# A change to a kernel

A Trainium2 kernel in Tile for eight cores. Each change is traced through the code before it is run; then its result is given, and at the end why.

## The inputs

From the reference program:

~~~python
kernel_name = 'mk_adaln_d1_jaxref_r4_85f897'
~~~

The reference program's inputs, by name, type and shape, before any split over the cores:

~~~text
L0_attn_x: bfloat16 [1, 2048, 1024]
L0_attn_Wq: bfloat16 [1024, 1024]
L0_attn_Wk: bfloat16 [1024, 256]
L0_attn_Wv: bfloat16 [1024, 256]
L0_attn_Wo: bfloat16 [1024, 1024]
L0_ffn_route_w: bfloat16 [8, 1024]
L0_ffn_A: bfloat16 [8, 16, 1024]
L0_ffn_Bw: bfloat16 [8, 1024, 16]
L0_c: bfloat16 [1, 1024]
L0_wmod: bfloat16 [1024, 6144]
~~~

## The kernel

This version passes the check below.

~~~python
from contextlib import ExitStack
import numpy as np
import concourse.bass as bass
from concourse import mybir
F32 = mybir.dt.float32
BF = mybir.dt.bfloat16
FP16 = mybir.dt.float16
U32 = mybir.dt.uint32
ACT = mybir.ActivationFunctionType
ALU = mybir.AluOpType
AX = mybir.AxisListType
ET = mybir.EngineType
PSUM = bass.MemoryType.PSUM
GROUPS = [list(range(8))]
MESH = ("core_a", "core_b", "hbm")
SCALE = 1.0 / float(np.sqrt(32.0))
STAND = 3.3 / (0.7978845608 * 32.0)
NC = 8
CT = 256
TK = 32
def input_shard_spec():
    return {
        "L0_attn_Wq": (None, MESH),
        "L0_attn_Wk": (None, MESH),
        "L0_attn_Wv": (None, MESH),
    }
def _tables():
    import ml_dtypes
    bf = ml_dtypes.bfloat16
    inv = (1.0 / 500000.0 ** (np.arange(0, 32, 2, dtype=np.float32) / 32)).astype(np.float32)
    fr = np.outer(np.arange(2048, dtype=np.float32), inv).astype(np.float32)
    c, s = np.cos(fr), np.sin(fr)
    cc = np.concatenate([c, c], 1).reshape(16, 128, 32).transpose(1, 0, 2)
    ss = np.concatenate([s, s], 1).reshape(16, 128, 32).transpose(1, 0, 2)
    rope = np.stack([cc, ss], 2).reshape(128, 16 * 2 * 32).astype(np.float16)
    eye = np.eye(128, dtype=np.float32)
    i = np.arange(128)
    pm = 0.25 * np.concatenate([i[:, None] // 4 == i[None, :] // 4, i[:, None] % 32 == i[None, :] % 32], 1)
    pm = np.ascontiguousarray(pm).astype(np.float32)
    iota = np.tile(np.arange(8, dtype=np.float32), (128, 1))
    f32c = np.ascontiguousarray(np.concatenate([eye, iota], 1)).astype(np.float32)
    qm = np.where(i[None, :] > i[:, None], -1e30, 0.0)
    dm = np.zeros((128, 4, 128), np.float32)
    for j in range(2):
        for t in range(64):
            dm[64 * j + t, 0, t] = 1.0
            dm[64 * j + t, 1, 64 + t] = 1.0
            dm[64 * j + t, 2, :t] = -1e30
            dm[64 * j + t, 3, :64 + t] = -1e30
    bfc = np.concatenate([dm.reshape(128, 512), eye, qm], 1).astype(bf)
    return dict(rope=rope, pm=pm, f32c=f32c, bfc=bfc, eyeh=eye.astype(np.float16))
def kernel(tc, ins, outs):
    nc = tc.nc
    tb = {k: nc.inline_tensor(v, name="k_" + k) for k, v in _tables().items()}
    with ExitStack() as st:
        _body(tc, nc, ins, outs[0], tb, st)
def _after(tc, inst, dep):
    tc.add_manual_dep(inst.ins, dep.ins.name, mybir.DependencyInfo(
        mybir.DependencyClass.Sync, mybir.DependencyReason.DATA), reason="order")
def _body(tc, nc, ins, out, tb, st):
    x = ins["L0_attn_x"]
    cst = st.enter_context(tc.sbuf_pool(name="cst", bufs=1))
    big = st.enter_context(tc.sbuf_pool(name="big", bufs=1))
    wk = st.enter_context(tc.sbuf_pool(name="wk", bufs=3))
    ppool = st.enter_context(tc.sbuf_pool(name="pp", bufs=6))
    ps_s = st.enter_context(tc.tile_pool(name="ps_s", bufs=2, space=PSUM))
    ps_v = st.enter_context(tc.tile_pool(name="ps_v", bufs=1, space=PSUM))
    ps_m = st.enter_context(tc.tile_pool(name="ps_m", bufs=2, space=PSUM))
    def mm(shape, dt, name):
        return ps_m.tile(shape, dt, tag="mm", name=name)
    hold = [0]
    def take():
        while hold[0] >= 99:
            yield -1
        hold[0] += 1
    def free():
        hold[0] -= 1
    startup = ExitStack()
    startup.enter_context(tc.manual_schedule(engines={ET.PE, ET.Activation, ET.DVE, ET.Pool, ET.SP}))
    nc.scalar.preload_act_table_set("natural_log_exp_and_others")
    pid = nc.sync.partition_id()
    cb_ = cst.tile([128, 8], BF, name="c_in")
    nc.scalar.dma_start(out=cb_[:], in_=ins["L0_c"][0, :].rearrange("(p k) -> p k", k=8))
    pmt = cst.tile([128, 2, 128], F32, name="pmt")
    nc.scalar.dma_start(out=pmt[:].rearrange("p a b -> p (a b)"), in_=tb["pm"][:, :])
    idh = cst.tile([128, 128], FP16, name="idh")
    nc.scalar.dma_start(out=idh[:], in_=tb["eyeh"][:, :])
    wm = big.tile([128, 6, 8, 128], BF, name="wm")
    wmv = ins["L0_wmod"].rearrange("(p k) (m c) -> p k m c", k=8, m=6)
    def load_wm(m):
        return nc.sync.dma_start(out=wm[:, m], in_=wmv[:, :, m, bass.ds(pid * 128, 128)])
    xo = big.tile([128, NC, 256], BF, name="xo")
    xv = x[0].rearrange("(c s) (h d) -> h s c d", c=NC, h=4)
    xa = big.tile([128, NC, 256], BF, name="xa")
    xav = x[0].rearrange("(c r t) (h f) -> r (t h) c f", c=NC, r=8, h=4)
    def load_xa(a, b):
        return nc.sync.dma_start(out=xa[:, a:b, :], in_=xav[bass.ds(pid, 1), :, a:b, :].rearrange("o p c f -> (o p) c f"))
    load_xa(0, 1)
    load_wm(1)
    load_wm(0)
    wqkv = big.tile([128, 8, 192], BF, name="wqkv")
    nc.sync.dma_start(out=wqkv[:, :, 0:128], in_=ins["L0_attn_Wq"].rearrange("(k p) n -> p k n", p=128))
    nc.sync.dma_start(out=wqkv[:, :, 128:160], in_=ins["L0_attn_Wk"].rearrange("(k p) n -> p k n", p=128))
    nc.sync.dma_start(out=wqkv[:, :, 160:192], in_=ins["L0_attn_Wv"].rearrange("(k p) n -> p k n", p=128))
    rope = cst.tile([128, 16, 2, 32], FP16, name="rope")
    nc.sync.dma_start(out=rope[:].rearrange("p t a d -> p (t a d)"), in_=tb["rope"][:, :])
    fc = cst.tile([128, 136], F32, name="fc")
    bfc = cst.tile([128, 768], BF, name="bfc")
    nc.sync.dma_start(out=bfc[:], in_=tb["bfc"][:, :])
    def late0(dep):
        _after(tc, load_xa(1, 4), dep)
        _after(tc, nc.sync.dma_start(out=fc[:], in_=tb["f32c"][:, :]), dep)
        _after(tc, load_xa(4, 8), dep)
    eyef, iota8 = fc[:, 0:128], fc[:, 128:136]
    dm = bfc[:, 0:512].rearrange("p (a b) -> p a b", a=4)
    idb, qmask = bfc[:, 512:640], bfc[:, 640:768]
    wo = big.tile([128, 8, 1024], BF, name="wo")
    an = big.tile([128, 1024], BF, name="an")
    rn = big.tile([8, 1024], BF, name="rn")
    bwn = big.tile([128, 8, 8, 16], BF, name="bwn")
    def late1(dep):
        for m in (2, 4, 3, 5):
            _after(tc, load_wm(m), dep)
        _after(tc, nc.sync.dma_start(out=an[:], in_=ins["L0_ffn_A"].rearrange("e r d -> (e r) d")), dep)
        _after(tc, nc.sync.dma_start(out=rn[:], in_=ins["L0_ffn_route_w"][:, :]), dep)
    def late2(dep):
        for h in range(4):
            _after(tc, nc.sync.dma_start(out=xo[32 * h:32 * h + 32, :, :], in_=xv[h, bass.ds(pid * TK, TK), :, :]), dep)
        wov = ins["L0_attn_Wo"].rearrange("(k p) n -> p k n", p=128)
        bwv = ins["L0_ffn_Bw"].rearrange("e (j p) r -> p e j r", p=128)
        for k in range(8):
            _after(tc, nc.sync.dma_start(out=bwn[:, k], in_=bwv[:, k]), dep)
        for k in range(8):
            _after(tc, nc.sync.dma_start(out=wo[:, k], in_=wov[:, k]), dep)
    q4s = [big.tile([128, 2, 4, 64], FP16, name=f"q4_{c}") for c in range(NC)]
    k4s = [big.tile([128, 2, 2, 64], FP16, name=f"k4_{c}") for c in range(NC)]
    V = big.tile([128, 16, 33], BF, name="V")
    ones = cst.tile([128, 128], F32, name="ones")
    onesh = cst.tile([128, 128], FP16, name="onesh")
    half = cst.tile([128, 2], F32, name="half")
    Lst = cst.tile([128, NC, 8], F32, name="Lst")
    nc.gpsimd.memset(half[:, 0:1], -0.5)
    nc.gpsimd.memset(half[:, 1:2], 0.5)
    nc.gpsimd.memset(onesh[:], 0.0)
    nc.gpsimd.memset(onesh[0:1, :], 1.0)
    wb = cst.tile([128, 192], FP16, name="wb")
    nc.gpsimd.memset(wb[:], 0.0)
    ab = cst.tile([128, 144], FP16, name="ab")
    nc.gpsimd.memset(ab[:], 0.0)
    nc.gpsimd.memset(V[:, :, 32:33], 1.0)
    nc.gpsimd.memset(ones[:], 1.0)
    def init_qk(c):
        nc.gpsimd.memset(q4s[c][:, :, :, 32:64], 0.0)
        nc.gpsimd.memset(k4s[c][:, :, :, 32:33], 1.0)
        nc.gpsimd.memset(k4s[c][:, :, :, 33:64], 0.0)
    kT = big.tile([128, 2048], FP16, name="kT")
    for c in range(NC):
        init_qk(c)
    scs = cst.tile([128, 8, 3], BF, name="scs")
    def silu_c():
        cf = cst.tile([128, 8], F32, name="cf")
        nc.vector.tensor_copy(cf[:], cb_[:])
        ce = cst.tile([128, 8], F32, name="ce")
        nc.scalar.activation(ce[:], cf[:], ACT.Exp, scale=-1.0)
        yield
        nc.vector.tensor_scalar(ce[:], ce[:], 1.0, None, op0=ALU.add)
        nc.vector.reciprocal(ce[:], ce[:])
        nc.vector.tensor_tensor(cf[:], cf[:], ce[:], op=ALU.mult)
        res = cst.tile([128, 8], F32, name="res")
        nc.vector.tensor_copy(scs[:, :, 0], cf[:])
        nc.vector.tensor_tensor(res[:], cf[:], scs[:, :, 0], op=ALU.subtract)
        yield
        nc.vector.tensor_copy(scs[:, :, 1], res[:])
        nc.vector.tensor_tensor(res[:], res[:], scs[:, :, 1], op=ALU.subtract)
        nc.vector.tensor_copy(scs[:, :, 2], res[:])
        yield
    def mods(ms, tag, out_m):
        n = len(ms)
        pm = mm([128, n, 3], F32, "pm" + tag)
        for i, m in enumerate(ms):
            for k in range(8):
                nc.tensor.matmul(pm[:, i, :], lhsT=wm[:, m, k, :], rhs=scs[:, k, :],
                                 start=(k == 0), stop=(k == 7))
        if tag == "a":
            yield
        mod1 = cst.tile([128, n], F32, name="mod1" + tag)
        red = nc.vector.tensor_reduce(mod1[:], pm[:], axis=AX.X, op=ALU.add)
        if tag == "a":
            late0(red)
        mod = cst.tile([128, 8, n], F32, name="mod" + tag)
        with tc.collective(replica_groups=GROUPS, shared_outs=[mod[:]], sems=1, stream="m" + tag) as cc:
            (recv,) = cc.sems
            inc = cc.remote_dma_broadcast_einops(mod[:], mod1[:], remote_sem=recv, repeat="R p f -> S p R f")
            cc.wait_inc(recv, inc, acquire=[mod[:]])
        out_m.update({m: mod[:, :, i] for i, m in enumerate(ms)})
        yield 0
    def ln_stats(srcs, tag, w):
        n = len(srcs)
        st6 = wk.tile([128, n, 6], F32, tag="st6" + tag, name="st6" + tag)
        mv = wk.tile([128, 2, n], F32, tag="mv" + tag, name="mv" + tag)
        for i, src in enumerate(srcs):
            nc.vector.bn_stats(st6[:, i, :], src)
            nc.vector.bn_aggr(mv[:, :, i], st6[:, i, :])
        return mv
    def ln_mean(mv, tag, w):
        n = mv.shape[2]
        pl = mm([128, 2, n], F32, "pl")
        nc.tensor.matmul(pl[:].rearrange("p a n -> p (a n)"), lhsT=pmt[:, w, :], rhs=mv[:].rearrange("p a n -> p (a n)"),
                         start=True, stop=True)
        ms = wk.tile([128, 2, n], F32, tag="ms" + tag, name="ms" + tag)
        nc.vector.tensor_copy(ms[:], pl[:])
        d = wk.tile([128, n], F32, tag="d" + tag, name="d" + tag)
        nc.vector.tensor_tensor(d[:], mv[:, 0, :], ms[:, 0, :], op=ALU.subtract)
        nc.vector.tensor_tensor(d[:], d[:], d[:], op=ALU.mult)
        return ms, d
    def ln_rstd(ms, d, tag, w):
        n = d.shape[1]
        pl2 = mm([128, n], F32, "pl2")
        nc.tensor.matmul(pl2[:], lhsT=pmt[:, w, :], rhs=d[:], start=True, stop=True)
        rs = wk.tile([128, n], F32, tag="rs" + tag, name="rs" + tag)
        nc.vector.scalar_tensor_tensor(rs[:], pl2[:], 1e-5, ms[:, 1, :], op0=ALU.add, op1=ALU.add)
        nc.gpsimd.tensor_tensor(rs[:], rs[:], half[:, 0:1].to_broadcast([128, n]), op=ALU.pow)
        return rs
    def xhat(src, ms, rs, i, tag, eng=None):
        xh = wk.tile([128, 256], FP16, tag="xh" + tag, name="xh" + tag, bufs=8 if tag == "1" else 2)
        (eng or nc.vector).tensor_scalar(xh[:], src, ms[:, 0, i:i + 1], rs[:, i:i + 1], op0=ALU.subtract, op1=ALU.mult)
        return xh
    def xh_transposed(xh, dst, order, act=False):
        pt = mm([128, 2, 128], FP16, "pth")
        for k in range(2):
            nc.tensor.transpose(pt[:, k, :], xh[:, k * 128:(k + 1) * 128], idh[:])
        (nc.scalar.copy if act else nc.vector.tensor_copy)(dst.rearrange("p (h k) t -> p k h t", h=4),
                              pt[:].rearrange("p k (%s) -> p k h t" % order, h=4))
    gathered = set()
    hTg = [big.tile([128, 8, 8, TK], FP16, name=f"hTg{c}") for c in range(NC)]
    hown = [big.tile([128, 8, TK], FP16, name=f"hown{c}") for c in range(NC)]
    def send_h(c):
        g = hTg[c]
        with tc.collective(replica_groups=GROUPS, shared_outs=[g[:]], sems=1, stream=f"h{c % 2}") as cc:
            (recv,) = cc.sems
            inc = cc.remote_dma_broadcast_einops(g[:], hown[c][:], remote_sem=recv, repeat="R p k t -> S p k R t")
            cc.wait_inc(recv, inc, acquire=[g[:]])
        gathered.add(c)
    def ln1(cs, send=True):
        n = len(cs)
        t = "n%d" % n
        st6 = wk.tile([128, n, 6], F32, tag="st6" + t, name="st6" + t)
        mv = wk.tile([128, 2, n], F32, tag="mv" + t, name="mv" + t)
        for i, c in enumerate(cs):
            nc.vector.bn_stats(st6[:, i, :], xa[:, c, :])
            nc.vector.bn_aggr(mv[:, :, i], st6[:, i, :])
            yield 1
        ms, d = ln_mean(mv, t, 0)
        yield 2
        rs = ln_rstd(ms, d, t, 0)
        yield 2
        if cs[0] == 4:
            nb = wk.tile([128, n], F32, tag="nb", name="nb")
            nc.vector.scalar_tensor_tensor(nb[:], ms[:, 0, :], -1.0, rs[:], op0=ALU.mult, op1=ALU.mult)
            xhs = []
            for i, c in enumerate(cs):
                xh = wk.tile([128, 256], FP16, tag="xh1", name="xh1", bufs=8)
                nc.scalar.activation(xh[:], xa[:, c, :], ACT.Identity, scale=rs[:, i:i + 1], bias=nb[:, i:i + 1])
                xhs.append(xh)
                yield 1
        else:
            xhs = [xhat(xa[:, c, :], ms, rs, i, "1") for i, c in enumerate(cs)]
        yield 2
        for i, c in enumerate(cs):
            xh_transposed(xhs[i], hown[c][:], "t h", cs[0] == 4)
            if send:
                send_h(c)
            yield 1
    P = {}
    M2 = {}
    def prep_post():
        def gate(raw, name):
            sg = cst.tile([128, 8], F32, name=name + "_s")
            nc.vector.tensor_scalar(sg[:], raw, 0.0, 2.0, op0=ALU.is_ge, op1=ALU.mult)
            mg = cst.tile([128, 8], F32, name=name + "_m")
            nc.vector.tensor_scalar(mg[:], raw, -1.0, None, op0=ALU.mult)
            nc.vector.tensor_tensor(mg[:], mg[:], raw, op=ALU.max)
            nc.vector.tensor_scalar(mg[:], mg[:], 0.25, None, op0=ALU.max)
            nc.vector.tensor_scalar(sg[:], sg[:], -1.0, None, op0=ALU.add)
            nc.vector.tensor_tensor(mg[:], mg[:], sg[:], op=ALU.mult)
            return mg
        arr = big.tile([128, 8, 136], BF, name="arr")
        pa = mm([128, 8, 128], BF, "pa")
        for k in range(8):
            nc.tensor.transpose(pa[:, k, :], an[:, k * 128:(k + 1) * 128], idb)
        nc.scalar.copy(arr[:, :, 0:128], pa[:])
        yield 1
        pr = mm([128, 8, 8], BF, "pr")
        for k in range(8):
            nc.tensor.transpose(pr[:, k, :], rn[:, k * 128:(k + 1) * 128], idb[0:8, 0:8])
        nc.vector.tensor_copy(arr[:, :, 128:136], pr[:])
        yield 2
        ga = gate(M2[2], "ga")
        gab = big.tile([128, 256], F32, name="gab")
        yield from take()
        pg = mm([128, 256], F32, "pg")
        for h in range(4):
            dg = wk.tile([128, 2, 128], F32, tag="dg", name="dg")
            for k in range(2):
                nc.scalar.activation(dg[:, k, :], eyef, ACT.Copy, scale=ga[:, h * 2 + k:h * 2 + k + 1])
            yield 2
            nc.tensor.matmul(pg[32 * h:32 * h + 32, :], lhsT=ones[:, 0:32], rhs=dg[:].rearrange("p a b -> p (a b)"),
                             start=True, stop=True, tile_position=(0, 32 * h), skip_group_check=True)
        nc.vector.tensor_copy(gab[:], pg[:])
        free()
        yield 1
        cb1 = cst.tile([128, 8], F32, name="cb1")
        nc.vector.tensor_scalar(cb1[:], M2[4], 1.0, None, op0=ALU.add)
        sbh = cst.tile([128, 8], FP16, name="sbh")
        nc.vector.tensor_copy(sbh[:], M2[3])
        ar = big.tile([128, 8, 144], FP16, name="ar")
        rf = wk.tile([128, 8, 8], F32, tag="rf", name="rf")
        nc.vector.tensor_tensor(rf[:], arr[:, :, 128:136], cb1[:].unsqueeze(2).to_broadcast([128, 8, 8]), op=ALU.mult)
        nc.vector.tensor_copy(ar[:, :, 128:136], rf[:])
        nc.vector.tensor_tensor(ar[:, :, 136:144], rf[:], ar[:, :, 128:136], op=ALU.subtract)
        for k in range(8):
            if k % 2:
                nc.scalar.activation(ar[:, k, 0:128], arr[:, k, 0:128], ACT.Copy, scale=cb1[:, k:k + 1])
            else:
                nc.vector.tensor_scalar(ar[:, k, 0:128], arr[:, k, 0:128], cb1[:, k:k + 1], None, op0=ALU.mult)
            if k % 2 == 1:
                yield 1
        yield 1
        pb_ = mm([1, 136], F32, "pbias")
        for k in range(8):
            nc.tensor.matmul(pb_[:], lhsT=sbh[:, k:k + 1], rhs=arr[:, k, :], start=(k == 0), stop=(k == 7))
        abf = cst.tile([1, 136], F32, name="abf")
        nc.vector.tensor_copy(abf[:], pb_[:])
        nc.vector.tensor_copy(ab[0:1, 0:136], abf[:])
        nc.vector.tensor_tensor(ab[0:1, 136:144], abf[:, 128:136], ab[0:1, 128:136], op=ALU.subtract)
        yield 1
        gb = gate(M2[5], "gb")
        bwr = big.tile([128, 8, 8, 16], BF, name="bwr")
        for j in range(8):
            nc.vector.tensor_scalar(bwr[:, j], bwn[:, :, j, :], gb[:, j:j + 1], None, op0=ALU.mult)
            if j % 2 == 1:
                yield 1
        yield 2
        pb = mm([128, 8, 128], BF, "pb")
        for j in range(8):
            nc.tensor.transpose(pb[:, j, :], bwr[:, j].rearrange("p e r -> p (e r)"), idb)
        bwg = big.tile([128, 1024], BF, name="bwg")
        nc.vector.tensor_copy(bwg[:], pb[:].rearrange("p a b -> p (a b)"))
        P.update(gab=gab, ar=ar, ab=ab, bwg=bwg)
        yield 1
    qT = big.tile([128, 2, 2048], FP16, name="qT")
    wf = big.tile([128, 8, 192], FP16, name="wf")
    kap = cst.tile([128, 1], F32, name="kap")
    def fold_wqkv(M):
        ca1 = cst.tile([128, 8], F32, name="ca1")
        nc.vector.tensor_scalar(ca1[:], M[1], 1.0, None, op0=ALU.add)
        sah = cst.tile([128, 8], FP16, name="sah")
        nc.vector.tensor_copy(sah[:], M[0])
        stand_scale()
        for k in (5, 7, 6, 4, 3, 2, 1, 0):
            if k % 3 == 2:
                nc.scalar.activation(wf[:, k, :], wqkv[:, k, :], ACT.Copy, scale=ca1[:, k:k + 1])
            else:
                nc.vector.tensor_scalar(wf[:, k, :], wqkv[:, k, :], ca1[:, k:k + 1], None, op0=ALU.mult)
        yield
        pb = mm([1, 192], F32, "pbq")
        for k in range(8):
            nc.tensor.matmul(pb[:], lhsT=sah[:, k:k + 1], rhs=wqkv[:, k, :], start=(k == 0), stop=(k == 7))
        nc.vector.tensor_copy(wb[0:1, :], pb[:])
    def stand_scale():
        sq = cst.tile([128, 8, 32], F32, name="sq")
        s1 = cst.tile([128, 1], F32, name="s1")
        nc.scalar.activation(sq[:], wqkv[:, :, 128:160], ACT.Square, accum_out=s1[:])
        pk = mm([128, 1], F32, "pkap")
        nc.tensor.matmul(pk[:], lhsT=ones[:], rhs=s1[:], start=True, stop=True)
        nc.vector.tensor_copy(kap[:], pk[:])
        nc.gpsimd.tensor_tensor(kap[:], kap[:], half[:, 1:2], op=ALU.pow)
        nc.gpsimd.tensor_scalar(kap[:], kap[:], -STAND, None, op0=ALU.mult)
    def exact_block0():
        q4, k4 = q4s[0], k4s[0]
        pt = mm([128, 3, 128], FP16, "pt0")
        for p in range(2):
            nc.tensor.transpose(pt[:, p, :], q4[:, 0, 2 * p:2 * p + 2, :].rearrange("p h d -> p (h d)"), idh[:])
        nc.tensor.transpose(pt[:, 2, :], k4[:, 0].rearrange("p j d -> p (j d)"), idh[:])
        qk0 = wk.tile([128, 3, 128], FP16, tag="qk0", name="qk0")
        nc.vector.tensor_copy(qk0[:], pt[:])
        yield 1
        mx = wk.tile([128, 2, 2], F32, tag="mx", name="mx")
        s0t = ps_s.tile([128, 2, 2, CT], F32, tag="s", name="s00")
        pdd = [s0t[:, j, :, 0:128] for j in range(2)]
        for j in range(2):
            nc.tensor.matmul(pdd[j], lhsT=idb, rhs=qmask.unsqueeze(1).to_broadcast([128, 2, 128]),
                             start=True, stop=False, skip_group_check=True)
        for p in range(2):
            for j in range(2):
                nc.tensor.matmul(pdd[j][:, p, :], lhsT=qk0[64 * j:64 * j + 32, p, :],
                                 rhs=qk0[64 * j:64 * j + 32, 2, :], start=False, stop=True,
                                 tile_position=(64 * j, 0), skip_group_check=True)
        yield 1
        for j in range(2):
            nc.vector.tensor_reduce(mx[:, :, j], pdd[j], axis=AX.X, op=ALU.max)
        nc.vector.tensor_scalar(q4[:, 0, :, 32], mx[:].rearrange("p a j -> p (a j)"), -1.0, None, op0=ALU.mult)
    first_mm = {}
    def qkv(c):
        q4, k4 = q4s[c], k4s[c]
        yield from take()
        ps = mm([128, 2, 192], F32, "qkv")
        def rope_of(b0, n):
            bs = slice(b0, b0 + n)
            t0 = c * 2 + b0
            A = wk.tile([128, 2, 5, 32], FP16, tag="rA", name="rA")
            B = wk.tile([128, 2, 5, 32], FP16, tag="rB", name="rB")
            src = ps[:, bs, 0:160].rearrange("p b (h d) -> p b h d", d=32)
            nc.vector.tensor_tensor(A[:, bs], src, rope[:, t0:t0 + n, 0, :].unsqueeze(2).to_broadcast([128, n, 5, 32]), op=ALU.mult)
            nc.vector.tensor_tensor(B[:, bs], src, rope[:, t0:t0 + n, 1, :].unsqueeze(2).to_broadcast([128, n, 5, 32]), op=ALU.mult)
            nc.vector.tensor_tensor(q4[:, bs, :, 0:16], A[:, bs, 0:4, 0:16], B[:, bs, 0:4, 16:32], op=ALU.subtract)
            nc.vector.tensor_tensor(q4[:, bs, :, 16:32], A[:, bs, 0:4, 16:32], B[:, bs, 0:4, 0:16], op=ALU.add)
            def kb(t, lo):
                return t[:, bs, 4:5, lo:lo + 16].to_broadcast([128, n, 2, 16])
            nc.vector.tensor_tensor(k4[:, bs, :, 0:16], kb(A, 0), kb(B, 16), op=ALU.subtract)
            nc.vector.tensor_tensor(k4[:, bs, :, 16:32], kb(A, 16), kb(B, 0), op=ALU.add)
            (nc.scalar.copy if c < 4 else nc.vector.tensor_copy)(V[:, t0:t0 + n, 0:32], ps[:, bs, 160:192])
        def stand_of(b0, n):
            l1 = wk.tile([128, 2, 4], F32, tag="l1", name="l1")
            nc.vector.tensor_reduce(l1[:, b0:b0 + n], q4[:, b0:b0 + n, :, 0:32], axis=AX.X, op=ALU.add,
                                    apply_absolute_value=True)
            nc.vector.tensor_scalar(q4[:, b0:b0 + n, :, 32], l1[:, b0:b0 + n], kap[:, 0:1], None, op0=ALU.mult)
        for b in range(2):
            for k in range(8):
                i = nc.tensor.matmul(ps[:, b, :],
                                     lhsT=hTg[c][:, k, 4 * b:4 * b + 4, :].rearrange("p r t -> p (r t)"),
                                     rhs=wf[:, k, :], start=(k == 0), stop=False)
                if c not in first_mm:
                    first_mm[c] = i
                if c == 0 and k % 2 == 1 and k < 7:
                    yield 1
            nc.tensor.matmul(ps[:, b, :], lhsT=onesh[:], rhs=wb[:], start=False, stop=True)
            if c == 0:
                rope_of(b, 1)
                if b == 1:
                    stand_of(1, 1)
                    free()
                    yield 2
                    yield from exact_block0()
                    hold[0] += 1
            elif b == 1:
                rope_of(0, 2)
                stand_of(0, 2)
            if b == 1:
                free()
            if c == 0 or b == 1:
                yield 1
        yield 4
        pq = mm([128, 3, 256], FP16, "pq")
        for b in range(2):
            for p in range(2):
                nc.tensor.transpose(pq[:, p, b * 128:(b + 1) * 128],
                                    q4[:, b, 2 * p:2 * p + 2, :].rearrange("p h d -> p (h d)"), idh[:])
            nc.tensor.transpose(pq[:, 2, b * 128:(b + 1) * 128], k4[:, b].rearrange("p j d -> p (j d)"), idh[:])
        nc.vector.tensor_copy(kT[:, c * CT:(c + 1) * CT], pq[:, 2, :])
        (nc.scalar.copy if c < 4 else nc.vector.tensor_copy)(qT[:, :, c * CT:(c + 1) * CT], pq[:, 0:2, :])
        yield 1
    ctx = {}
    cgs = {}
    def emit_S(stp):
        c, kb = stp["k"]
        off = max(0, kb - 2 * c) * 128
        s = ps_s.tile([128, 2, 2, CT], F32, tag="s", name="s")
        diag = kb >= 2 * c
        if diag:
            for t in range(2):
                for j in range(2):
                    r = slice(64 * j, 64 * j + 64)
                    nc.tensor.matmul(s[:, j, :, off:off + 128], lhsT=dm[r, t, :],
                                     rhs=dm[r, 2 + t, :].unsqueeze(1).to_broadcast([64, 2, 128]),
                                     start=(t == 0), stop=False, tile_position=(64 * j, 0), skip_group_check=True)
        for j in range(2):
            nc.tensor.matmul(s[:, j, :, off:], lhsT=kT[64 * j:64 * j + 33, kb * 128:(kb + 1) * 128],
                             rhs=qT[64 * j:64 * j + 33, :, c * CT + off:(c + 1) * CT],
                             start=not diag, stop=True, tile_position=(64 * j, 0), skip_group_check=True)
        Pt = ppool.tile([128, 2, 2, CT], BF, tag="P", name="P")
        nc.scalar.activation(Pt[:, :, :, off:], s[:, :, :, off:], ACT.Exp, scale=SCALE)
        stp["P"] = Pt
    def emit_PV(stp):
        c, kb = stp["k"]
        if kb == 0:
            ctx[c] = [ps_v.tile([128, 2, 2, 2, 33], F32, tag=f"pv{t}", name=f"pv{t}") for t in range(2)]
        pvs = ctx[c]
        Pt = stp["P"]
        for j in range(2):
            for p in range(2):
                for b in range(max(0, kb - 2 * c), 2):
                    for t in range(2):
                        r = slice(64 * t, 64 * t + 64)
                        nc.tensor.matmul(pvs[t][:, j, p, b, :], lhsT=Pt[r, j, p, b * 128:(b + 1) * 128], rhs=V[r, kb, :],
                                         start=(kb == 0 and j == 0 and b == 0 and p == 0), stop=(kb == 2 * c + b),
                                         tile_position=(64 * t, 0), skip_group_check=True)
        if kb < 2 * c + 1:
            return
        pa = wk.tile([128, 2, 2, 2, 33], F32, tag="pva", name="pva")
        nc.vector.tensor_copy(pa[:], pvs[0][:])
        pv = wk.tile([128, 2, 2, 2, 33], F32, tag="pvs", name="pvs")
        nc.vector.tensor_tensor(pv[:], pvs[1][:], pa[:], op=ALU.add)
        ctxn = wk.tile([128, 2, 2, 2, 32], BF, tag="ctxn", name="ctxn")
        L = Lst[:, c, :].rearrange("p (j q b) -> p j q b", j=2, q=2)
        nc.gpsimd.tensor_copy(L, pv[:, :, :, :, 32])
        rc = wk.tile([128, 2, 2, 2], F32, tag="rc", name="rc")
        nc.vector.reciprocal(rc[:], pv[:, :, :, :, 32])
        for j in range(2):
            nc.vector.tensor_tensor(ctxn[:, :, :, j, :].rearrange("t b p d -> t p b d"), pv[:, j, :, :, 0:32],
                                    rc[:, j].unsqueeze(3).to_broadcast([128, 2, 2, 32]), op=ALU.mult)
        ctx[c] = ctxn
    def send_ctx(c):
        ctxn = ctx[c]
        pc = mm([128, CT], BF, "pc")
        for b in range(2):
            nc.tensor.transpose(pc[:, b * 128:(b + 1) * 128], ctxn[:, b].rearrange("p a b d -> p (a b d)"), idb)
        ctxT = wk.tile([128, 8, TK], BF, tag="ctxT", name="ctxT")
        nc.vector.tensor_copy(ctxT[:].rearrange("p s t -> p (s t)"), pc[:])
        cg = big.tile([128, 8, TK], BF, name=f"cg{c}")
        with tc.collective(replica_groups=GROUPS, shared_outs=[cg[:]], sems=1, stream=f"a{c % 2}") as cc:
            (recv,) = cc.sems
            inc = cc.remote_dma_broadcast_einops(cg[:], ctxT[:], remote_sem=recv, rearrange="R p S t -> S p R t")
            cc.wait_inc(recv, inc, acquire=[cg[:]])
        cgs[c] = cg
    def post(c):
        cg = cgs[c]
        gab, ar, ab, bwg = P["gab"], P["ar"], P["ab"], P["bwg"]
        yield from take()
        w = mm([128, 256], F32, "w")
        for r in range(8):
            for n in range(4):
                nc.tensor.matmul(w[32 * n:32 * n + 32, :], lhsT=cg[:, r, :], rhs=wo[:, r, n * 256:(n + 1) * 256],
                                 start=(r == 0), stop=(r == 7), tile_position=(0, 32 * n), skip_group_check=True)
        x1 = wk.tile([128, 256], F32, tag="x1", name="x1")
        nc.vector.tensor_tensor(x1[:], w[:], gab[:], op=ALU.mult)
        free()
        (nc.vector if c == NC - 1 else nc.gpsimd).tensor_tensor(x1[:], x1[:], xo[:, c, :], op=ALU.add)
        mv = ln_stats([x1[:]], "2", 1)
        yield 3
        ms, d = ln_mean(mv, "2", 1)
        yield 2
        rs = ln_rstd(ms, d, "2", 1)
        xh = xhat(x1[:], ms, rs, 0, "2")
        yield 3
        h2 = wk.tile([128, 8, TK], FP16, tag="h2", name="h2")
        xh_transposed(xh, h2[:], "h t")
        yield 2
        pr = mm([TK, 144], F32, "pr2")
        for k in range(8):
            nc.tensor.matmul(pr[:], lhsT=h2[:, k, :], rhs=ar[:, k, :], start=(k == 0), stop=False)
        nc.tensor.matmul(pr[:], lhsT=onesh[:, 0:TK], rhs=ab[:], start=False, stop=True)
        lg = wk.tile([TK, 16], F32, tag="lg", name="lg")
        nc.vector.tensor_copy(lg[:, 8:16], pr[:, 136:144])
        nc.vector.tensor_tensor(lg[:, 0:8], pr[:, 128:136], lg[:, 8:16], op=ALU.add)
        m8 = wk.tile([TK, 8], F32, tag="m8", name="m8")
        nc.vector.max(m8[:], lg[:, 0:8])
        i8 = wk.tile([TK, 8], U32, tag="i8", name="i8")
        nc.vector.max_index(i8[:], m8[:], lg[:, 0:8])
        ix = wk.tile([TK, 1], F32, tag="ix", name="ix")
        nc.vector.tensor_copy(ix[:], i8[:, 0:1])
        rw = wk.tile([TK, 8], F32, tag="rw", name="rw")
        nc.vector.tensor_scalar(rw[:], iota8[0:TK], ix[:, 0:1], m8[:, 0:1], op0=ALU.is_equal, op1=ALU.mult)
        wh = wk.tile([TK, 8, 16], BF, tag="wh", name="wh")
        nc.vector.tensor_tensor(wh[:], pr[:, 0:128].rearrange("p (e r) -> p e r", r=16),
                                rw[:].unsqueeze(2).to_broadcast([TK, 8, 16]), op=ALU.mult)
        yield 4
        pw = mm([128, TK], BF, "pw")
        nc.tensor.transpose(pw[:], wh[:].rearrange("p e r -> p (e r)"), idb[0:TK, 0:TK])
        whT = wk.tile([128, TK], BF, tag="whT", name="whT")
        nc.vector.tensor_copy(whT[:], pw[:])
        yield 2
        po = mm([128, 256], F32, "po")
        for n in range(4):
            nc.tensor.matmul(po[32 * n:32 * n + 32, :], lhsT=whT[:], rhs=bwg[:, n * 256:(n + 1) * 256],
                             start=True, stop=True, tile_position=(0, 32 * n), skip_group_check=True)
        x2 = wk.tile([128, 256], BF, tag="x2", name="x2")
        nc.vector.tensor_tensor(x2[:], po[:], x1[:], op=ALU.add)
        og = big.tile([128, 8, 256], BF, name=f"og{c % 4}", tag=f"og{c % 4}")
        with tc.collective(replica_groups=GROUPS, shared_outs=[og[:]], sems=1, stream=f"o{c % 2}") as cc:
            (recv,) = cc.sems
            inc = cc.remote_dma_broadcast_einops(og[:], x2[:], remote_sem=recv, repeat="R p f -> S p R f")
            cc.wait_inc(recv, inc, acquire=[og[:]])
        for h in range(4):
            eng = nc.scalar if (c == NC - 1 and h % 2) else nc.sync
            eng.dma_start(out=out[0, c * CT:(c + 1) * CT, h * 256:(h + 1) * 256].rearrange("(r t) d -> t r d", t=TK),
                          in_=og[32 * h:32 * h + 32])
        yield 1
    def run(*gens):
        for g in gens:
            for _ in g:
                pass
    l0 = ln1([0], send=False)
    l1 = ln1([1, 2, 3], send=False)
    sc = silu_c()
    M1 = {}
    mg = mods((0, 1), "a", M1)
    next(l0)
    next(sc)
    next(l0)
    next(sc)
    next(l0)
    next(sc)
    next(l0)
    next(mg)
    next(mg)
    run(l0)
    send_h(0)
    run(fold_wqkv(M1))
    junk = ps_v.tile([128, 512], F32, tag="pv0", name="junk")
    for _ in range(4):
        nc.tensor.matmul(junk[:, 0:384], lhsT=idh[:], rhs=wqkv[:, 0:2, :].rearrange("p a b -> p (a b)"),
                         start=True, stop=True)
    next(l1)
    next(l1)
    next(l1)
    q0 = qkv(0)
    for n in range(40):
        if next(q0, None) is None:
            break
        if n in (3, 5, 7, 8, 9, 10):
            next(l1)
        if n in (8, 9, 10):
            send_h(n - 7)
    run(l1)
    startup.close()
    tc.no_sync_barrier()
    steps = [dict(k=(c, kb)) for c in range(NC) for kb in range(2 * c + 2)]
    tasks = [("l4", lambda: ln1([4, 5, 6, 7])), ("q1", lambda: qkv(1)), ("mb", lambda: mods((2, 4, 3, 5), "b", M2)),
             ("q2", lambda: qkv(2)), ("q3", lambda: qkv(3)), ("q4", lambda: qkv(4)), ("pp", prep_post),
             ("q5", lambda: qkv(5)), ("p0", lambda: post(0)),
             ("p1", lambda: post(1)), ("q6", lambda: qkv(6)), ("p2", lambda: post(2)), ("p3", lambda: post(3)),
             ("q7", lambda: qkv(7)), ("p4", lambda: post(4)), ("p5", lambda: post(5)), ("p6", lambda: post(6))]
    sent = {}
    done = {"q0"}
    active = []
    LA = 2
    pe = [0.0]
    mm0 = nc.tensor.matmul
    def startable(name, i):
        if name[0] == "q":
            return int(name[1:]) in gathered
        if name[0] == "p" and name != "pp":
            return "pp" in done and sent.get(int(name[1:]), 10 ** 6) + 4 <= i
        return True
    def cost():
        return 0
    def advance(a, i):
        try:
            d = next(a[1])
            a[2] = i + abs(d)
            return d
        except StopIteration:
            active.remove(a)
            done.add(a[0])
    def fill(i, budget):
        n = 0
        while n < budget:
            k = 0
            while k < len(tasks) and len(active) < 3:
                if startable(tasks[k][0], i):
                    nm, f = tasks.pop(k)
                    active.append([nm, f(), i])
                else:
                    k += 1
                    if k > 2:
                        break
            a = next((a for a in active if a[2] <= i), None)
            if a is None:
                return
            if advance(a, i) != -1:
                n += 1
    def force(name):
        if name[0] == "q" and int(name[1:]) not in gathered:
            force("l1" if int(name[1:]) < 4 else "l4")
        while name not in done:
            a = next((a for a in active if a[0] == name), None)
            if a is None:
                k = next(k for k, t in enumerate(tasks) if t[0] == name)
                nm, f = tasks.pop(k)
                a = [nm, f(), 0]
                active.append(a)
            blocked = advance(a, 0) == -1
            for o in list(active):
                if o is not a and (blocked or o[0] == "l4"):
                    advance(o, 0)
    late1(first_mm[0])
    fill(0, 1)
    emitted = 0
    for i, s in enumerate(steps):
        c = s["k"][0]
        while emitted < min(len(steps), i + 1 + LA):
            force("q%d" % steps[emitted]["k"][0])
            if steps[emitted]["k"] == (2, 0):
                late2(first_mm[2])
            emit_S(steps[emitted])
            emitted += 1
        look = 3 if c < 2 else 7
        force("q%d" % steps[min(i + look, len(steps) - 1)]["k"][0])
        fill(i, 2)
        emit_PV(s)
        if i + 1 == len(steps) or steps[i + 1]["k"][0] != c:
            send_ctx(c)
            sent[c] = i
    active.insert(0, ["p7", post(NC - 1), 0])
    i = len(steps) + 4
    while active or tasks:
        fill(i, 1)
        for a in list(active):
            if advance(a, i) == -1:
                continue
        i += 1
~~~

## The check

Each version is built for the chip and then run in the instruction-level simulator with its race detector on. The run must end, and the outputs must be finite and agree with the reference within bounds. A version can fail by a data race, a semaphore race, a deadlock, NaN or inf, wrong values, a read of memory that it has not written, or a refusal by the build. The simulator fills memory that was never written with NaN and refuses most reads of bytes that still belong to an earlier tile. Tile gives a tile its slot at its first write; tiles of one tag take their slots in the order in which the code first writes them, while other ready work may be reordered; a deadlock over slots is found when the kernel is built.

## Change 1, to the kernel above

~~~diff
--- before.py
+++ after.py
@@ -61,7 +61,7 @@
     x = ins["L0_attn_x"]
     cst = st.enter_context(tc.sbuf_pool(name="cst", bufs=1))
     big = st.enter_context(tc.sbuf_pool(name="big", bufs=1))
-    wk = st.enter_context(tc.sbuf_pool(name="wk", bufs=3))
+    wk = st.enter_context(tc.sbuf_pool(name="wk", bufs=4))
     ppool = st.enter_context(tc.sbuf_pool(name="pp", bufs=6))
     ps_s = st.enter_context(tc.tile_pool(name="ps_s", bufs=2, space=PSUM))
     ps_v = st.enter_context(tc.tile_pool(name="ps_v", bufs=1, space=PSUM))
@@ -70,7 +70,7 @@
         return ps_m.tile(shape, dt, tag="mm", name=name)
     hold = [0]
     def take():
-        while hold[0] >= 99:
+        while hold[0] >= 1:
             yield -1
         hold[0] += 1
     def free():
@@ -222,7 +222,7 @@
         nc.gpsimd.tensor_tensor(rs[:], rs[:], half[:, 0:1].to_broadcast([128, n]), op=ALU.pow)
         return rs
     def xhat(src, ms, rs, i, tag, eng=None):
-        xh = wk.tile([128, 256], FP16, tag="xh" + tag, name="xh" + tag, bufs=8 if tag == "1" else 2)
+        xh = wk.tile([128, 256], FP16, tag="xh" + tag, name="xh" + tag, bufs=8 if tag == "1" else 4)
         (eng or nc.vector).tensor_scalar(xh[:], src, ms[:, 0, i:i + 1], rs[:, i:i + 1], op0=ALU.subtract, op1=ALU.mult)
         return xh
     def xh_transposed(xh, dst, order, act=False):
@@ -625,6 +625,7 @@
     run(l1)
     startup.close()
     tc.no_sync_barrier()
+    st.enter_context(tc.manual_schedule(engines={ET.PE, ET.Activation, ET.DVE, ET.Pool, ET.SP}))
     steps = [dict(k=(c, kb)) for c in range(NC) for kb in range(2 * c + 2)]
     tasks = [("l4", lambda: ln1([4, 5, 6, 7])), ("q1", lambda: qkv(1)), ("mb", lambda: mods((2, 4, 3, 5), "b", M2)),
              ("q2", lambda: qkv(2)), ("q3", lambda: qkv(3)), ("q4", lambda: qkv(4)), ("pp", prep_post),
~~~

### Trace

1. Hunks in order.
   - `wk` goes from `bufs=3` to `bufs=4`: every `wk` tag without its own `bufs` gains a slot.
   - `take()` spins at `hold[0] >= 1` instead of 99. This gates the `mm` PSUM tag (two slots) at trace time.
   - `xh2` goes from 2 slots to 4.
   - `manual_schedule` over PE, Activation, DVE, Pool and SP is entered after `startup.close()`, so the steady part keeps written order.

2. Space, in bytes per partition, small tiles rounded to 32.
   - `big`: wm 12288, xo and xa 8192, wqkv 3072, wo 16384, an, rn and bwn 6144, q4s 8192, k4s 4096, V 1056, kT 4096, hTg 32768, hown 4096, arr, gab, ar, bwr and bwg 9600, qT 8192, wf 3072, cg 4096, og 16384. Sum 141728.
   - `cst` is about 9472 and P is 6 × 2048 = 12288.
   - `wk` tags with default depth sum to about 9920, times 4 = 39680; `xh1` adds 4096 and `xh2` 2048.
   - Total 209312. The Trainium skill's SBUF page leaves about 208 KiB = 212992 usable. It fits by about 3.6 KB; the margin is thin and depends on padding.

3. Do PSUM banks change? `s` takes 2 × 2, `pv0` and `pv1` one each, `mm` two: eight, as before.

4. Can `take` spin for ever in Python? `qkv(0)` goes 0→1, free→0, `hold[0] += 1`→1, free→0, so steady work starts at 0. For c>0, `qkv` has no yield between `take` and `free`; neither does `post`. Only `pg` in `prep_post` holds across yields, four of `yield 2`. A forced q gets -1, and then `if o is not a and (blocked or ...)` advances `pp` until its `free()`. In `fill`, a -1 sets `a[2] = i + 1`, so the entry is not picked again. The tail loop advances every active entry. The spin ends.

5. With written order, does any tile wait for a slot that only a later line releases? For `mm`: while `pg` lives, the others (`pl`, `pl2`, `pth`, `pq`, `pc`, `pw`, `po`, `pr2`) are each written and drained inside one advance. That makes at most two live. If slots rotated strictly, `pg` would block the second such tile; but the startup section, also under `manual_schedule`, already holds q0's `ps` while `pl` (n=3) and `pl2` (n=5) are taken, and Tile hands slots out from a free pool.

6. Attention, first trip: S(0), S(1), S(2) are written before PV(0). S(2) needs the slot read by Exp(0), already written ahead of it. Middle: S(i+2) needs Exp(i), also earlier. P has at most three live of six. `pv0`/`pv1` for c need the `pa` copy and the `pv` add of c-1, both emitted at c-1's last kb. Last: nothing new follows.

7. `wk` across interleaved posts: `x1` lives from `w` to `x2`. `fill` starts tasks only while `len(active) < 3`, and p7 is inserted afterwards, so at most four posts are live; `x1`, `ms2`, `rs2`, `h2`, `wh` have four slots. `xh2` crosses `yield 3` and also has four. `xh1` needs at most 4 of 8. Each `dg` is consumed by the matmul after its yield, before the next h.

8. `og` has one slot per c%4. p4 reuses p0's, and p7 p3's. p3 may start from i=23 once `pp` is done; two advances per step leave it finished well before i=71.

9. Do the delayed tasks read anything before its load is written? `late2` appears when (2,0), index 6, is emitted at i=4. `pp` reaches `bwn` only after its four `yield 2`, and blocked forcing drives it only while `pg` is held. `M2` is filled when `mb` runs at i=0, before `pp` is started. `first_mm[2]` exists because `force("q2")` precedes `late2`.

10. Do waits on SP or the collectives block ahead of their producer? Each `wait_inc` follows its own broadcast, each `_after` names an earlier instruction, and all cores run one order. The engine carrying `wait_inc` is not printed, but startup uses the same form for `mods` and `send_h`. The stack closes `manual_schedule` before the earlier-entered pools.

11. Weighing: no fault followed through. The riskiest points are the SBUF total and slot cycles under fixed order; the sum in step 2 and, for `mm`, `while hold[0] >= 1` with the drains inside each advance close them. The forecast is a pass, with a slot deadlock as the leading alternative.

Verdict before the run: it passes the check (chance of passing: 77 in 100).

### Result

The version passed the check.

## Why change 1 passed

A near version deadlocked:

~~~text
concourse.bass_interp.DeadlockException: Deadlock detected!
Tile xh2_2723 (needed by I-2724, InstTensorScalarPtr from kernel.py::226) is waiting for a slot of tag 'xh2' (without tag= or offset=, a tile's tag is its name) of pool 'wk' (bufs=2); all of that tag's slots are held by xh2_2688, xh2_2716.
If the tiles on a line above must be live at the same time, raise bufs= for their tag or give some of them another tag.
Core 0, ins I-2755, InstTensorCopy from kernel.py::501 deadlocked waiting for instruction I-2724, InstTensorScalarPtr from kernel.py::226 to start in instruction I-2755
[cut]
~~~

From that version to this one:

~~~diff
--- before.py
+++ after.py
@@ -62,5 +62,5 @@
     cst = st.enter_context(tc.sbuf_pool(name="cst", bufs=1))
     big = st.enter_context(tc.sbuf_pool(name="big", bufs=1))
-    wk = st.enter_context(tc.sbuf_pool(name="wk", bufs=3))
+    wk = st.enter_context(tc.sbuf_pool(name="wk", bufs=4))
     ppool = st.enter_context(tc.sbuf_pool(name="pp", bufs=6))
     ps_s = st.enter_context(tc.tile_pool(name="ps_s", bufs=2, space=PSUM))
@@ -223,5 +223,5 @@
         return rs
     def xhat(src, ms, rs, i, tag, eng=None):
-        xh = wk.tile([128, 256], FP16, tag="xh" + tag, name="xh" + tag, bufs=8 if tag == "1" else 2)
+        xh = wk.tile([128, 256], FP16, tag="xh" + tag, name="xh" + tag, bufs=8 if tag == "1" else 4)
         (eng or nc.vector).tensor_scalar(xh[:], src, ms[:, 0, i:i + 1], rs[:, i:i + 1], op0=ALU.subtract, op1=ALU.mult)
         return xh
~~~

The change fixes the program order of PE, Activation, DVE, Pool and SP after startup, so a tile can wait for ever if the instruction that would release its slot is written later on an engine already held. The place most exposed is `xh2` in `post`: `xhat` writes it, then `yield 3`, and only the next advance runs `xh_transposed`, whose PE transposes release it. Other posts can run `xhat` in between. `fill` admits a task only while `len(active) < 3`, and `post(NC - 1)` is inserted afterwards without that test. At most four posts therefore coexist, and `bufs=8 if tag == "1" else 4` gives each its slot.

The near version kept `else 2`. Its message says `xh2_2723` waits while `xh2_2688` and `xh2_2716` hold both slots, and that the later `InstTensorCopy` I-2755 waits for I-2724, the `xhat` write. Three posts were between `xhat` and transpose; the releasing reads likely stood behind the blocked DVE instruction. The printed near diff also raises the pool from 3 to 4. That covers default-depth tags held by up to four posts, such as `x1`; whether depth 3 would fail there is not run. The deciding rule, that a tile waits until a slot of its tag is free, comes from the message.

On a chip. No chip run of this version is shown, and a pass in the simulator leaves that open.

The trace in hindsight. The forecast was right. Step 7 decided it: at most four posts, and "`xh2` crosses `yield 3` and also has four". Step 11 names the SBUF total and the `mm` gate as the closing points and passes over `xh2`, which the near run shows to be the live risk.

Step 8 says of `og` "two advances per step leave it finished well before i=71"; this is an estimate, not a run of the schedule. Step 5's "Tile hands slots out from a free pool" agrees with the message, which names holders of slots. Step 2's total rests on assumed small-tile padding; the result settles that the build found room. Step 10 left open which engine carries `wait_inc`: by default it holds none, and later accesses to the acquired buffers wait.

To carry over. When a change fixes instruction order for engines whose code interleaves several generators, count for each tag how many tiles can be live at once, from first write to last read, and compare that with the tag's own `bufs`, explicit overrides included.
